# A change to a kernel

A Trainium2 kernel in Tile. Each change is traced through the code before it is run; then its result is given, and at the end why.

## The inputs

From the reference program:

~~~python
kernel_name = 'mk_decoder_preln_d1_seqx_r4_9d57a5'
~~~

The reference program's inputs, by name, type and shape:

~~~text
x: float32 [8, 256, 1024]
ctx_4096: float32 [8, 256, 1024]
L0_attn_Win: float32 [128, 1024]
L0_attn_bin: float32 [128]
L0_attn_ln1_w: float32 [4, 128]
L0_attn_ln1_b: float32 [4, 128]
L0_attn_phz_re: float32 [4, 128]
L0_attn_phz_im: float32 [4, 128]
L0_attn_lc_re: float32 [4, 128]
L0_attn_lc_im: float32 [4, 128]
L0_attn_sc_lin: float32 [4, 128]
L0_attn_ln2_w: float32 [4, 128]
L0_attn_ln2_b: float32 [4, 128]
L0_attn_W1: float32 [4, 512, 128]
L0_attn_b1: float32 [4, 512]
L0_attn_W2: float32 [4, 128, 512]
L0_attn_b2: float32 [4, 128]
L0_attn_lnl_w: float32 [128]
L0_attn_lnl_b: float32 [128]
L0_attn_Wout: float32 [1024, 128]
L0_attn_bout: float32 [1024]
L0_xattn_conv_w: float32 [1, 2, 7]
L0_xattn_bn_gamma: float32 [1]
L0_xattn_bn_beta: float32 [1]
L0_ffn_gate_w: float32 [1024, 8]
L0_ffn_expert_w: float32 [8, 1024, 1024]
~~~

## The kernel

This version passes the check below. Parts that the changes do not touch are left out, as marked.

~~~python
import contextlib
import itertools
from contextlib import ExitStack
import concourse.bass as bass
import concourse.tile as tile
from concourse import mybir
from concourse.masks import make_identity
from concourse._compat import with_exitstack
F32 = mybir.dt.float32
U8 = mybir.dt.uint8
I32 = mybir.dt.int32
AF = mybir.ActivationFunctionType
ALU = mybir.AluOpType
AX = mybir.AxisListType
P = 128
B, S, D = 8, 256, 1024
NT = B * S // P
DEPTH, DIM, DFF = 4, 128, 512
NK = D // P
NCH = 4
CT = 512
E = 8
EPS = 1e-5
TOPC = 154
DROP = S - TOPC
TILES = 4
EARLY = 2
HEADS = 2
MORE = B * S // P - TILES
HELD = 5
LISTED = 26
ALWAYS = 4
BRANCHES = 8
FAR = 1 << 20
SENT = -3.4028234663852886e38
TINY = 1e-30
TAPS = 7
PARTS = 4
GH = B * NK // PARTS
TRIALS = 5
SHARE = -0.2563
REACH = 0.6
SLOPE = 84.0
_COLS = {}
# ... lines 45 to 53 left out
NVEC = _at
@with_exitstack
def decoder_kernel(ctx: ExitStack, tc: tile.TileContext, x_t, x_rows, ctx_t, vecs, win_t, w1_t, w2_t, wout_t,
                   bout, gate_w, expert_w, out):
    nc = tc.nc
    const = ctx.enter_context(tc.tile_pool(name="const", bufs=1))
    until_routed = ctx.enter_context(ExitStack())
    xpool = ctx.enter_context(tc.tile_pool(name="x", bufs=1, side="right"))
    maskp = until_routed.enter_context(tc.tile_pool(name="mask", bufs=1, side="right"))
    statp = until_routed.enter_context(tc.tile_pool(name="stats", bufs=1, side="right"))
    w1p = until_routed.enter_context(tc.tile_pool(name="w1", bufs=1, side="right"))
    until_gates = ctx.enter_context(ExitStack())
    psum = until_gates.enter_context(tc.tile_pool(name="psum", bufs=2, space=bass.MemoryType.PSUM))
    tp_bufs, mm_bufs, st_bufs = 2, 3, 2
    def ps_tp():
        return psum.tile([P, CT], F32, tag="tp", name="ps_tp", bufs=tp_bufs)
    def ps_mm():
        return psum.tile([P, CT], F32, tag="mm", name="ps_mm", bufs=mm_bufs)
    def ps_st():
        return psum.tile([P, CT], F32, tag="st", name="ps_st", bufs=st_bufs)
    psum_cols = until_gates.enter_context(tc.tile_pool(name="psum_cols", bufs=1, space=bass.MemoryType.PSUM))
    shared = psum_cols.tile([P, 16, 32], F32, name="ps_cols")
    places = itertools.cycle(range(16))
    def ps_cols():
        return shared[:, next(places), :]
    ident = const.tile([P, P], F32, name="ident")
    make_identity(nc, ident)
    ones = const.tile([P, P], F32, name="ones")
    nc.gpsimd.memset(ones, 1.0)
    mean_x = const.tile([P, P], F32, name="mean_x")
    nc.gpsimd.memset(mean_x, 1.0 / D)
    mean_w = const.tile([P, 1], F32, name="mean_w")
    nc.gpsimd.memset(mean_w, 1.0 / DIM)
    root = const.tile([P, NT // NCH], F32, name="minus_half")
    nc.gpsimd.memset(root, -0.5)
    center = const.tile([P, P], F32, name="center")
    nc.vector.tensor_scalar(center, ident, 1.0 / DIM, None, ALU.subtract)
    eps_t = const.tile([P, 1], F32, name="eps_t")
    nc.gpsimd.memset(eps_t, EPS)
    upper = const.tile([P, P], F32, name="upper")
# ... lines 94 to 96 left out
    def numbered(name, pattern, n, base=0, step=1, pool=const):
        i = pool.tile([P, n], I32, name=f"{name}_i")
        nc.gpsimd.iota(i, pattern=pattern, base=base, channel_multiplier=step)
        f = pool.tile([P, n], F32, name=name)
        nc.gpsimd.tensor_copy(f, i)
        return f
    token = numbered("token", [[P, NT]], NT, base=P)
    ebase = numbered("ebase", [[TILES * P, E]], E, step=0)
    ejump = numbered("ejump", [[(MORE - TILES) * P, E]], E, base=(E - 1) * TILES * P, step=0)
    dram = ctx.enter_context(tc.tile_pool(name="dram", bufs=1, space=bass.MemoryType.DRAM))
    SLOTS = E * (TILES + MORE) * P
    meta = dram.tile([SLOTS + P, HELD], F32, name="meta")
    x2_rows = dram.tile([P + B * S, D], F32, name="x2_rows")
    vec = const.tile([P, NVEC], F32, name="vec")
    nc.scalar.dma_start(out=vec, in_=vecs)
    gw = const.tile([P, NK, E], F32, name="gw")
    nc.scalar.dma_start(out=gw, in_=gate_w)
    bo = const.tile([P, NK], F32, name="bo")
    nc.scalar.dma_start(out=bo, in_=bout)
    def col(name, i=0):
        at, n = _COLS[name]
        return vec[:, at + i : at + i + 1]
    def cols(name):
        at, n = _COLS[name]
        return vec[:, at : at + n]
    xs = [xpool.tile([P, NK, CT], F32, tag=f"x{c}", name=f"x{c}") for c in range(NCH)]
    mean_of = const.tile([P, NT], F32, name="mean_of")
    inv_std = const.tile([P, NT], F32, name="inv_std")
    def over_features(rs):
        rb = ps_st()
        for q in range(4):
            nc.tensor.transpose(rb[:, q * P : (q + 1) * P], rs[:, q : q + 1].to_broadcast([P, P]), ident)
        return rb
    def after(ins, others, reason):
        for o in others:
            tc.add_manual_dep(ins, o.name, mybir.DependencyInfo(
                mybir.DependencyClass.Sync, mybir.DependencyReason.DATA), reason=reason)
    with ExitStack() as early:
        tkp = early.enter_context(tc.tile_pool(name="topk", bufs=1))
        v = nc.vector
        fails = tkp.tile([P, PARTS], F32, name="fails", bufs=1)
        place = tkp.tile([P, 8], F32, name="place", bufs=1)
        for r in range(8):
            nc.gpsimd.memset(place[:, r : r + 1], float(r + 1))
        power = tkp.tile([P, GH], F32, name="power", bufs=1)
        nc.gpsimd.memset(power, 0.5)
        def signs(n):
            return float(S - 2 * n)
        def load_ctx(hb):
            ctx_h = tkp.tile([P, GH, S], F32, tag="ctx", name="ctx", bufs=2)
            for q in range(GH // 4):
                b, g = divmod(hb * (GH // 4) + q, 2)
                nc.sync.dma_start(out=ctx_h[:, 4 * q : 4 * q + 4, :].rearrange("p j c -> p (j c)"),
                                  in_=ctx_t[b, g])
            return ctx_h
        ctxs = []
        def search(hb):
            ctx_h = ctxs[hb] if hb < len(ctxs) else load_ctx(hb)
            def small(name, n=1, dt=F32):
                shape = [P, GH] if n == 1 else [P, GH, n]
                return tkp.tile(shape, dt, tag=f"tk_{name}", name=f"tk_{name}", bufs=2)
            def pair(name, dt=F32):
                return tkp.tile([P, 2, GH], dt, tag=f"tk_{name}", name=f"tk_{name}", bufs=2)
# ... lines 160 to 166 left out
            ends = tkp.tile([P, 2, 2, GH], F32, tag="tk_ends", name="tk_ends", bufs=2)
# ... lines 168 to 173 left out
            for n in range(TRIALS - 1):
                for i in range(GH):
                    junk = tkp.tile([P, S], F32, tag="tkj", name="tkj")
# ... lines 177 to 195 left out
            for i in range(GH):
                hid = tkp.tile([P, S], F32, tag="hid", name="hid")
# ... lines 198 to 203 left out
            oh, prod = small("oh", 8), small("prod", 8)
            v.tensor_tensor(oh, place.unsqueeze(1).to_broadcast([P, GH, 8]),
                            k.unsqueeze(2).to_broadcast([P, GH, 8]), ALU.is_equal)
            v.tensor_tensor(prod, oh, m8, ALU.mult)
# ... lines 208 to 223 left out
        waiting = [search(hb) for hb in range(PARTS)]
        going = []
        steps = 0
        def advance(n):
            nonlocal steps
            for _ in range(n):
                if waiting and (not going or (len(going) == 1 and steps >= 3)):
                    going.append(waiting.pop(0))
                while going:
                    one = going.pop(0)
                    if next(one, True) is None:
                        going.append(one)
                        break
                    if waiting:
                        going.append(waiting.pop(0))
                steps += 1
        smax = statp.tile([P, 2, B, NK], F32, name="smax")
        ssum = statp.tile([P, 2, B, NK], F32, name="ssum")
        def kept_and_dropped(c):
            for u in range(2):
                b = 2 * c + u
                for k in range(NK):
                    src = xs[c][:, k, u * S : (u + 1) * S]
                    comb = statp.tile([P, 2, S], F32, tag="comb", name="comb", bufs=3)
                    for st, (x0, x1, op) in enumerate(((src, mask[:, b, k, :], ALU.mult),
                                                       (src, comb[:, 0, :], ALU.subtract))):
                        nc.vector.tensor_tensor_reduce(comb[:, st, :], x0, x1, 1.0, SENT, op, ALU.max,
                                                       accum_out=smax[:, st, b, k : k + 1])
                    for st in range(2):
                        nc.scalar.activation(comb[:, st, :], comb[:, st, :], AF.Copy,
                                             accum_out=ssum[:, st, b, k : k + 1])
        def normed_x1(c):
            rb = over_features(inv_std[:, 4 * c : 4 * c + 4])
            for g in range(2):
                o = slice(4 * g, 4 * g + 4)
                nc.vector.tensor_tensor(xs[c][:, o, :], xs[c][:, o, :],
                                        rb.unsqueeze(1).to_broadcast([P, 4, CT]), ALU.mult)
        with ExitStack() as dec:
            wp = dec.enter_context(tc.tile_pool(name="wdec", bufs=1))
            w1 = w1p.tile([P, DEPTH, DFF], F32, name="w1")
            band = w1[:, 0:2, 0 : 3 * P]
            def band_tap(ch, k):
                if k == 0:
                    nc.gpsimd.memset(band[:, ch], 0.0)
                o = P + TAPS // 2 - k
                nc.vector.scalar_tensor_tensor(band[:, ch, o : o + P], ident, col("conv_w", ch * TAPS + k),
                                               band[:, ch, o : o + P], ALU.mult, ALU.add)
            w2 = wp.tile([P, DEPTH, DFF // P, DIM], F32, name="w2")
            win = wp.tile([P, NK, DIM], F32, tag="w_io", name="win")
            b1 = wp.tile([P, DEPTH * 4], F32, name="b1f")
            b2 = wp.tile([P, DEPTH], F32, name="b2f")
            turned_w = wp.tile([P, DEPTH, DIM], F32, name="turned_w")
            h = [wp.tile([P, CT], F32, tag=f"h{c}", name=f"h{c}") for c in range(NCH)]
            turn = wp.tile([P, DEPTH, 2, S], F32, name="turn")
            decay = wp.tile([P, DEPTH], F32, name="decay")
            init_a = wp.tile([P, DEPTH], F32, name="init_a")
            init_b = wp.tile([P, DEPTH], F32, name="init_b")
            lp = dec.enter_context(tc.tile_pool(name="lay", bufs=2))
            def line_tile(name):
                return lp.tile([P, CT], F32, tag="y", name=name, bufs=4)
            def columns_std(cols, out_):
                ve = lp.tile([P, 4], F32, tag="ve", name="ve", bufs=4)
                nc.vector.tensor_scalar(ve, cols[:, 0:4], EPS, None, ALU.add)
                nc.gpsimd.tensor_tensor(out_, ve, root, ALU.pow)
            def wide_inverse_std(src, out_):
                vr = ps_mm()
                for g in range(NK // 2):
                    sq = lp.tile([P, 2, CT], F32, tag="sq", name="sq")
                    nc.scalar.activation(sq, src[:, 2 * g : 2 * g + 2, :], AF.Square)
                    for k in range(2):
                        nc.tensor.matmul(out=vr, lhsT=mean_x, rhs=sq[:, k, :], start=(2 * g + k == 0),
                                         stop=(2 * g + k == NK - 1))
                line = line_tile("line")[0:1, :]
                nc.scalar.copy(line, vr[0:1, :])
                st = ps_cols()
                for q in range(4):
                    nc.tensor.transpose(st[:, q : q + 1], line[:, q * P : (q + 1) * P], ident[0:1, 0:1])
                columns_std(st, out_)
            nc.sync.dma_start(out=win, in_=win_t)
            def load_x(c):
                for g in range(2):
                    o = slice(4 * g, 4 * g + 4)
                    nc.sync.dma_start(out=xs[c][:, o, :], in_=x_t[c, :, o, :])
            rows = []
            def load_rows(c):
                r = maskp.tile([P, CT // P, D], F32, tag="mask", name="rows")
                nc.sync.dma_start(out=r, in_=x_rows[c])
                mv = lp.tile([P, 4, 2], F32, tag="mv", name="mv")
                for q in range(4):
                    st = lp.tile([P, 2, 6], F32, tag="bn", name="bn", bufs=2)
                    for g in range(2):
                        nc.vector.bn_stats(st[:, g, :], r[:, q, g * CT : (g + 1) * CT])
                    nc.vector.bn_aggr(mv[:, q, :], st)
                nc.vector.tensor_copy(mean_of[:, 4 * c : 4 * c + 4], mv[:, :, 0])
                ve = lp.tile([P, 4], F32, tag="ve", name="ve", bufs=4)
                nc.vector.tensor_scalar(ve, mv[:, :, 1], EPS, None, ALU.add)
                rs = lp.tile([P, 4], F32, tag="rs0", name="rs0", bufs=4)
                nc.gpsimd.tensor_tensor(rs, ve, root, ALU.pow)
                rows.append(rs)
            load_rows(0)
            load_x(0)
            ctxs.append(load_ctx(0))
            nc.sync.dma_start(out=w1, in_=w1_t)
            nc.sync.dma_start(out=w2, in_=w2_t)
# ... lines 328 to 330 left out
            load_x(2)
            ctxs.append(load_ctx(1))
            load_rows(3)
            load_x(3)
            zero = tkp.tile([P, S], F32, tag="hid", name="zero")
# ... lines 336 to 339 left out
            mask = maskp.tile([P, B, NK, S], U8, tag="mask", name="mask")
            v = nc.vector
            def small(name):
                return wp.tile([P, DEPTH], F32, tag=f"tab_{name}", name=name)
            powers = []
            def phases(some):
# ... lines 346 to 349 left out
                for m, (pc, ps) in enumerate(powers):
                    n = 1 << m
                    lo, hi = slice(0, n), slice(n, 2 * n)
                    tmp = lp.tile([P, 2, 2, S], F32, tag="mi", name="tab_tmp")
# ... lines 354 to 369 left out
            with tc.high_priority():
# ... lines 371 to 399 left out
                pc, ps = ur, ui
                powers.append((pc, ps))
                for n in range(1, S.bit_length() - 1):
                    c2, s2, q0 = small(f"pc{n}"), small(f"ps{n}"), small(f"pq{n}")
# ... lines 404 to 408 left out
                    pc, ps = c2, s2
                    powers.append((pc, ps))
                phases(slice(0, 1))
                mod = small("mod")
# ... lines 413 to 427 left out
            off = wp.tile([P, NK], F32, name="off")
# ... lines 429 to 435 left out
            omm = lp.tile([P, CT], F32, tag="z", name="omm")
# ... lines 437 to 440 left out
            bin_c = wp.tile([P, 1], F32, name="bin_c")
            v.tensor_copy(bin_c, bp[:, 0:1])
            def start(c):
                hps = ps_tp()
                for k in range(NK):
                    nc.tensor.matmul(out=hps, lhsT=win[:, k, :], rhs=xs[c][:, k, :],
                                     start=(k == 0), stop=(k == NK - 1))
                rb = over_features(rows[c])
                rbs = lp.tile([P, CT], F32, tag="z", name="rbs")
                nc.scalar.copy(rbs, rb)
                v.tensor_tensor(h[c], hps, rbs, ALU.mult)
                nc.scalar.activation(h[c], h[c], AF.Identity, bias=bin_c)
            start(0)
            advance(2)
            t16 = wp.tile([P, 16], F32, name="t16")
# ... lines 456 to 472 left out
            def inverse_std(src):
                sq = line_tile("sq1")
                nc.scalar.activation(sq, src, AF.Square)
                st = ps_cols()
                for q in range(4):
                    nc.tensor.matmul(out=st[:, q : q + 1], lhsT=sq[:, q * P : (q + 1) * P], rhs=mean_w,
                                     start=True, stop=True)
                rs = lp.tile([P, 4], F32, tag="rs", name="rs", bufs=4)
                columns_std(st, rs)
                return over_features(rs)
            def both(v, dims):
                return v.unsqueeze(dims).to_broadcast([P, 2, 2, S])
            def recurrence(l, c):
# ... lines 486 to 490 left out
                mi = lp.tile([P, 2, 2, S], F32, tag="mi", name="mi", bufs=2)
                nc.vector.tensor_tensor(mi, both(s, 1), both(turn[:, l], 2), ALU.mult)
                for a, ini in enumerate((init_a, init_b)):
                    for q in range(2):
                        nc.vector.tensor_tensor_scan(
# ... lines 496 to 499 left out
            def second_norm(l, c, mi):
# ... lines 501 to 509 left out
                z = lp.tile([P, CT], F32, tag="z", name="z")
                nc.vector.tensor_tensor(z, xc, rbs, ALU.mult)
                return xc, z
            def feedforward(l, c, xc, z):
                fs = []
                for f in range(DFF // P):
# ... lines 516 to 518 left out
                    ft = lp.tile([P, CT], F32, tag="f", name="f", bufs=4)
                    nc.scalar.activation(ft, fps, AF.Silu, bias=b1[:, 4 * l + f : 4 * l + f + 1])
                    fs.append(ft)
                for f, ft in enumerate(fs):
                    nc.tensor.matmul(out=xc, lhsT=w2[:, l, f, :], rhs=ft, start=False,
                                     stop=(f == DFF // P - 1), skip_group_check=True)
                nc.scalar.activation(h[c], xc, AF.Identity, bias=b2[:, l : l + 1])
            def put_out(c):
                at_c = slice(4 * c, 4 * c + 4)
                rb = inverse_std(h[c])
                z = lp.tile([P, CT], F32, tag="z", name="z")
                nc.vector.tensor_tensor(z, h[c], rb, ALU.mult)
                mq = ps_cols()
                for q in range(4):
                    nc.tensor.matmul(out=mq[:, q : q + 1], lhsT=z[:, q * P : (q + 1) * P], rhs=wo_mean,
                                     start=True, stop=True)
                mb = over_features(mean_of[:, at_c])
                zm = line_tile("zm")
                v.tensor_tensor(zm, z, mb, ALU.add)
                v.scalar_tensor_tensor(mean_of[:, at_c], mq[:, 0:4], bo_mean, mean_of[:, at_c], ALU.add,
                                       ALU.add)
                for k in range(NK):
                    op = ps_tp()
                    nc.tensor.matmul(out=op, lhsT=wo[:, k, :], rhs=zm, start=True, stop=True)
                    v.scalar_tensor_tensor(xs[c][:, k, :], op, bo[:, k : k + 1], xs[c][:, k, :], ALU.add,
                                           ALU.add)
                wide_inverse_std(xs[c], inv_std[:, at_c])
            def weights_out():
                wo = wp.tile([P, NK, DIM], F32, tag="w_io", name="wo")
# ... lines 548 to 553 left out
                wo_mean = wp.tile([P, 1], F32, name="wo_mean")
# ... lines 555 to 560 left out
                bo_mean = wp.tile([P, 1], F32, name="bo_mean")
                v.tensor_reduce(bo_mean, bp[:, 0:NK], AX.X, ALU.add)
                v.tensor_scalar(bo, bo, bo_mean, None, ALU.subtract)
                for g in range(2):
# ... lines 565 to 568 left out
                    off = lp.tile([P, CT], F32, tag="z", name="off")
# ... lines 570 to 572 left out
                return wo, wo_mean, bo_mean
            cells = [(l, c) for l in range(DEPTH) for c in range(NCH)]
            last = len(cells) - NCH
            scanned, summed = {}, {}
            for n in range(len(cells) + 4):
                if n < len(cells):
                    scanned[n] = recurrence(*cells[n])
                if n == 0:
                    phases(slice(1, DEPTH))
                if n + 1 < NCH:
                    start(n + 1)
                if n == NCH:
                    wo, wo_mean, bo_mean = weights_out()
                if 0 <= n - 1 < len(cells):
# ... lines 587 to 593 left out
                for ch in range(2):
                    for k in range(TAPS):
                        if n == (ch + 1) * NCH + 2 + k // 2:
                            band_tap(ch, k)
                if last <= n - 4:
                    kept_and_dropped(cells[n - 4][1])
        advance(PARTS * (TRIALS + 3))
        bad = tkp.tile([P, 1], F32, name="bad", bufs=1)
# ... lines 602 to 604 left out
        any_ = tkp.tile([1, 1], I32, name="any", bufs=1)
        v.tensor_copy(any_, bp[0:1, 0:1])
        wrong = nc.values_load(any_[0:1, 0:1], min_val=0, max_val=P)
    with tc.If(wrong != 0):
        with tc.tile_pool(name="slow", bufs=2) as tkp:
            for b in range(B):
                for g in range(2):
                    raw = tkp.tile([P, 4, S], F32, tag="raw", name="raw", bufs=1)
                    nc.sync.dma_start(out=raw.rearrange("p j c -> p (j c)"), in_=ctx_t[b, g])
                    t = tkp.tile([P, 4, S], F32, tag="tk", name="tk")
                    nc.scalar.mul(t, raw[:, :, ::-1], -1.0)
                    for j in range(4):
                        w = t[:, j, :]
                        left = DROP
                        while left > 0:
                            m8 = tkp.tile([P, 8], F32, tag="m8", name="m8", bufs=4)
# ... lines 621 to 625 left out
                    nc.vector.tensor_scalar(mask[:, b, 4 * g : 4 * g + 4, :], t[:, :, ::-1], SENT,
                                            None, ALU.is_gt)
        for c in range(NCH):
            kept_and_dropped(c)
    ep = ctx.enter_context(tc.tile_pool(name="route", bufs=2))
    heads = ep.tile([P, HEADS * EARLY], I32, name="heads", bufs=1)
    nc.gpsimd.iota(heads, pattern=[[TILES * P, HEADS], [P, EARLY]], base=0, channel_multiplier=1)
    ROWS = SLOTS // P + 1
    vacant_i = ep.tile([P, ROWS], I32, name="vacant_i", bufs=1)
    nc.gpsimd.iota(vacant_i, pattern=[[1, ROWS]], base=0, channel_multiplier=1)
    vacant = ep.tile([P, ROWS, HELD], F32, name="vacant", bufs=1)
    nc.gpsimd.memset(vacant, 0.0)
    nc.gpsimd.tensor_copy(vacant[:, :, 0], vacant_i)
    past = ep.tile([P, ROWS], F32, name="past", bufs=1)
    for least in (2 * P, P):
        nc.gpsimd.tensor_scalar(past, vacant[:, :, 0], float(least), -float(P), ALU.is_ge, ALU.mult)
        nc.gpsimd.tensor_tensor(vacant[:, :, 0], vacant[:, :, 0], past, ALU.add)
    empty = [nc.scalar.dma_start(out=meta.rearrange("(p r) w -> p r w", p=P), in_=vacant).ins]
    mp = ps_st()
    for k in range(NK):
        nc.tensor.matmul(out=mp[:, 0:E], lhsT=mean_x, rhs=gw[:, k, :], start=(k == 0), stop=(k == NK - 1))
    gwm = ep.tile([P, E], F32, name="gwm", bufs=1)
    nc.vector.tensor_copy(gwm, mp[:, 0:E])
    gwc = ep.tile([P, NK, E], F32, name="gwc", bufs=1)
    nc.vector.tensor_tensor(gwc, gw, gwm.unsqueeze(1).to_broadcast([P, NK, E]), ALU.subtract)
    std = ep.tile([P, NT], F32, name="std", bufs=1)
    nc.vector.reciprocal(std, inv_std)
    sp_ = ctx.enter_context(tc.tile_pool(name="slots", bufs=2))
    with tc.tile_pool(name="xattn", bufs=2) as cp:
        NC = B * NK
        for st, n in ((0, TOPC), (1, DROP)):
            nc.vector.tensor_scalar(ssum[:, st], ssum[:, st], 1.0 / S, S / n, ALU.mult, ALU.mult)
        z_ps = ps_tp()
        zv = z_ps[:, 0:P].rearrange("p (q j) -> p q j", j=NK)
        for ch, src in enumerate((smax, ssum)):
            lines = src.rearrange("p s b j -> p (s b) j")
            nc.tensor.matmul(out=zv, lhsT=band[:, ch, P : 2 * P], rhs=lines, start=(ch == 0), stop=False)
            nc.tensor.matmul(out=zv[:, :, 1:NK], lhsT=band[:, ch, 2 * P :], rhs=lines[:, :, 0 : NK - 1],
# ... lines 664 to 666 left out
        share = cp.tile([P, P], F32, name="share", bufs=1)
        nc.gpsimd.memset(share, 1.0 / (B * D))
        def by_stream(t):
            return t.rearrange("p (s r) -> p s r", s=2)
        def stream_mean(src):
            one = cp.tile([P, 2], F32, tag="one", name="one")
            nc.vector.tensor_reduce(one, by_stream(src), AX.X, ALU.add)
            mp = ps_st()
            nc.tensor.matmul(out=mp[:, 0:2], lhsT=share, rhs=one, start=True, stop=True)
            return mp[:, 0:2]
        got = cp.tile([P, 2], F32, name="got", bufs=1)
        nc.vector.tensor_copy(got, stream_mean(z_ps[:, 0:P]))
        z = cp.tile([P, P], F32, name="zc", bufs=1)
        nc.vector.tensor_tensor(by_stream(z), by_stream(z_ps[:, 0:P]), got.unsqueeze(2).to_broadcast([P, 2, NC]),
                                ALU.subtract)
        zq = cp.tile([P, P], F32, name="zq", bufs=1)
        nc.vector.tensor_tensor(zq, z, z, ALU.mult)
        sd = cp.tile([P, 2], F32, name="bn_sd", bufs=1)
        nc.scalar.activation(sd, stream_mean(zq), AF.Sqrt, bias=eps_t)
        rsd = cp.tile([P, 2], F32, name="bn_rs", bufs=1)
# ... lines 687 to 690 left out
        gT = cp.tile([P, 2, B, NK], F32, name="gT", bufs=1)
        nc.scalar.activation(gT.rearrange("p s b j -> p (s b j)"), z, AF.Sigmoid)
        gd = cp.tile([P, B, NK], F32, name="gd", bufs=1)
        nc.vector.tensor_tensor(gd, gT[:, 0], gT[:, 1], ALU.subtract)
        lg = ep.tile([P, NT, 2 * E], F32, name="lg", bufs=1)
        nc.gpsimd.memset(lg, SENT)
        pay = ep.tile([P, 2, NT, HELD], F32, name="pay", bufs=1)
        for m in range(2):
            nc.vector.tensor_copy(pay[:, m, :, 0], token)
            nc.vector.memset(pay[:, m, :, 4], float(1 - m))
        count = ep.tile([P, E], F32, name="count", bufs=1)
        TC = NT // NCH
        def grid(name, bufs=2):
            return ep.tile([P, TC, E], F32, tag=name, name=name, bufs=bufs)
        def over_experts(v):
            return v.unsqueeze(2).to_broadcast([P, TC, E])
        scatters = []
        paid = []
        written = [[] for c in range(NCH)]
        def route(c, before):
            at_c = slice(TC * c, TC * c + TC)
            mv = ep.tile([P, TC, 2], F32, tag="ts_mv", name="ts_mv")
            lrow = ps_st()
            for k in range(NK):
                nc.tensor.matmul(out=lrow[0:E, :], lhsT=gwc[:, k, :], rhs=xs[c][:, k, :], start=(k == 0),
                                 stop=(k == NK - 1))
            lline = ep.tile([E, CT], F32, tag="lline", name="lline")
            nc.scalar.copy(lline, lrow[0:E, :])
            lt = ps_st()
            for q in range(TC):
                o = slice(q * P, (q + 1) * P)
                nc.tensor.transpose(lt[:, q * E : (q + 1) * E], lline[:, o], ident[0:E, 0:E])
            nc.vector.tensor_copy(lg[:, at_c, 0:E], lt[:, 0 : TC * E].rearrange("p (q e) -> p q e", q=TC))
            m8 = ep.tile([P, TC, 8], F32, tag="top8", name="top8")
            left = ep.tile([P, TC, 2 * E], F32, tag="leftover", name="leftover")
            df, wt, sel = grid("df"), grid("wt"), grid("sel")
            for q in range(TC):
                nc.vector.max(m8[:, q, :], lg[:, TC * c + q, 0:E])
            nc.vector.tensor_tensor(df, lg[:, at_c, 0:E], m8[:, :, 0:1].to_broadcast([P, TC, E]),
                                    ALU.subtract)
            nc.vector.memset(m8[:, :, 2:8], SENT)
# ... lines 732 to 735 left out
            for q in range(TC):
                o = slice(q * E, (q + 1) * E)
                first = before is None
                nc.tensor.matmul(out=rank[:, o], lhsT=upper, rhs=sel[:, q, :], start=True, stop=first)
                if not first:
                    nc.tensor.matmul(out=rank[:, o], lhsT=ones, rhs=before, start=False, stop=True)
                upto = ep.tile([P, E], F32, tag="upto", name="upto", bufs=6)
                if first:
                    nc.vector.tensor_copy(upto, sel[:, q, :])
                else:
                    nc.vector.tensor_tensor(upto, before, sel[:, q, :], ALU.add)
                before = upto
            rank = rank[:, 0 : TC * E].rearrange("p (q e) -> p q e", q=TC)
            slot, key = grid("slot"), grid("key")
            by_e = ebase.unsqueeze(1).to_broadcast([P, TC, E])
            nc.vector.scalar_tensor_tensor(slot, rank, float(TILES * P),
                                           ejump.unsqueeze(1).to_broadcast([P, TC, E]), ALU.is_ge, ALU.mult)
            nc.vector.tensor_tensor(slot, slot, rank, ALU.add)
            nc.vector.tensor_tensor(slot, slot, by_e, ALU.add)
            nc.vector.tensor_scalar(key, sel, -float(FAR), float(FAR), ALU.mult, ALU.add)
            nc.vector.tensor_tensor(key, key, by_e, ALU.add)
            low = ep.tile([P, TC], F32, tag="low", name="low")
# ... lines 758 to 762 left out
            def of_both(m, which, what):
                prod = grid("prod")
                nc.vector.tensor_tensor(prod, which, what, ALU.mult)
                got = ep.tile([P, TC], F32, tag=f"got{m}", name=f"got{m}")
                nc.vector.tensor_reduce(got, prod, AX.X, ALU.add)
                return got
            for m, which in enumerate((isa, isb)):
                at = ep.tile([P, TC], I32, tag=f"at{m}", name=f"at{m}", bufs=NCH)
                nc.vector.tensor_copy(at, of_both(m, which, slot))
                places.append(at)
            for q in range(TC):
                i = TC * c + q
                o = slice(q * P, (q + 1) * P)
                row = ep.tile([P, D], F32, tag="row", name="row", bufs=6)
                st = ep.tile([P, 2, 6], F32, tag="ts_st", name="ts_st", bufs=4)
                for g in range(2):
                    pt = ps_tp()
                    for k in range(4):
                        nc.tensor.transpose(pt[:, k * P : (k + 1) * P], xs[c][:, 4 * g + k, o], ident)
                    nc.scalar.activation(row[:, g * CT : (g + 1) * CT], pt, AF.Identity,
                                         bias=mean_of[:, i : i + 1])
                    stats = nc.vector.bn_stats(st[:, g, :], row[:, g * CT : (g + 1) * CT]).ins
                    if c == NCH - 1:
                        after(stats, paid, "the closing tiles' payload goes first")
                nc.vector.bn_aggr(mv[:, q, :], st)
                written[c].append(nc.sync.dma_start(out=x2_rows[(i + 1) * P : (i + 2) * P, :], in_=row).ins)
            with tc.high_priority() if c == NCH - 2 else contextlib.nullcontext():
                rs = ep.tile([P, TC], F32, tag="ts_rs", name="ts_rs")
                nc.vector.tensor_scalar(rs, mv[:, :, 1], EPS, None, ALU.add)
                nc.gpsimd.tensor_tensor(rs, rs, root, ALU.pow)
                nm = ep.tile([P, TC], F32, tag="ts_nm", name="ts_nm")
                nc.vector.scalar_tensor_tensor(nm, mv[:, :, 0], -1.0, rs, ALU.mult, ALU.mult)
                for m, what in enumerate((rs, nm)):
                    nc.vector.tensor_copy(pay[:, :, at_c, 2 + m], what.unsqueeze(1).to_broadcast([P, 2, TC]))
                nc.vector.tensor_tensor(df, df, over_experts(rs), ALU.mult)
                nc.scalar.activation(df, df, AF.Exp)
                nc.vector.tensor_tensor(wt, sel, df, ALU.mult)
                tot = ep.tile([P, TC], F32, tag="tot", name="tot")
                nc.vector.tensor_reduce(tot, wt, AX.X, ALU.add)
                nc.vector.reciprocal(tot, tot)
                nc.vector.tensor_tensor(wt, wt, over_experts(tot), ALU.mult)
                for m, which in enumerate((isa, isb)):
                    paid[:] = [nc.vector.tensor_copy(pay[:, m, at_c, 1], of_both(2 + m, which, wt)).ins]
            for q in range(TC):
                for m, at in enumerate(places):
                    move = nc.gpsimd.indirect_dma_start(
                        out=meta, out_offset=bass.IndirectOffsetOnAxis(ap=at[:, q : q + 1], axis=0),
                        in_=pay[:, m, TC * c + q, :], in_offset=None, bounds_check=SLOTS - 1,
                        oob_is_err=False).ins
                    for other in scatters:
                        tc.declare_no_dep(move, other, reason="distinct slots")
                    after(move, empty, "vacant first")
                    scatters.append(move)
                    written[c].append(move)
            return before
        until_gates.close()
        tp_bufs, mm_bufs, st_bufs = 3, 2, 3
        psum = ctx.enter_context(tc.tile_pool(name="psum_rows", bufs=2, space=bass.MemoryType.PSUM))
        def gated(c):
            sb = over_features(std[:, TC * c : TC * c + TC])
            for u in range(2):
                b = 2 * c + u
                for g in range(2):
                    gate = cp.tile([P, 4, S], F32, tag="gate", name="gate", bufs=4)
# ... lines 827 to 834 left out
        before = None
        gated(0)
        for c in range(NCH):
            if c + 1 < NCH:
                gated(c + 1)
            before = route(c, before)
            total = ps_st()
            if c == NCH - 2:
                nc.tensor.matmul(out=total[:, 0:E], lhsT=ones, rhs=before, start=True, stop=True)
                spare = ep.tile([P, E], F32, name="spare", bufs=1)
                nc.vector.tensor_scalar(spare, total[:, 0:E], -1.0 / P, float(EARLY), ALU.mult, ALU.add)
                upto = ep.tile([P, E], F32, name="upto_spare", bufs=1)
                nc.vector.scalar_tensor_tensor(upto, spare, 0.0, before, ALU.max, ALU.add)
# ... lines 848 to 851 left out
    wpool = ctx.enter_context(tc.tile_pool(name="wnext", bufs=1))
    tb = ctx.enter_context(tc.tile_pool(name="list", bufs=1))
    holders = itertools.cycle([(xpool, ("x0", "x1")), (xpool, ("x2", "x3"))])
    def weight_tiles(holder=None):
        pool, tags = holder or next(holders)
        return [pool.tile([P, NK, CT], F32, tag=tag, name=f"w_{tag}") for tag in tags]
    def load_weights(e):
        ws = weight_tiles()
        for g, w in enumerate(ws):
            for kh in range(2):
                h = NK // 2
                nc.sync.dma_start(
                    out=w[:, kh * h : (kh + 1) * h, :],
                    in_=expert_w[e, kh * h * P : (kh + 1) * h * P, g * CT : (g + 1) * CT].rearrange(
                        "(k p) o -> p k o", p=P))
        return [[ws[g][:, k, :] for g in range(2)] for k in range(NK)]
    def gather_weights(rows, holder=None):
        ws = weight_tiles(holder)
        by_k = []
        for k in range(NK):
            w = ws[k // 4][:, 2 * (k % 4) : 2 * (k % 4) + 2, :]
            nc.gpsimd.indirect_dma_start(
                out=w.rearrange("p g o -> p (g o)"), out_offset=None,
                in_=expert_w.rearrange("e k o -> (e k) o"),
                in_offset=bass.IndirectOffsetOnAxis(ap=rows[:, k : k + 1], axis=0),
                bounds_check=E * D - 1)
            by_k.append([w[:, g, :] for g in range(2)])
        return by_k
    def not_after(ins, others):
        for o in others:
            tc.declare_no_dep(ins, o, reason="tokens and slots of other chunks")
    ROWS_THEN = P + (NCH - 1) * CT
    def gathered(token, tag="src", bufs=4, apart=(), into=None):
        src = sp_.tile([P, D], F32, tag=tag, name="src", bufs=bufs)
        read = nc.gpsimd.indirect_dma_start(
            out=src, out_offset=None, in_=x2_rows[0:ROWS_THEN, :] if apart else x2_rows,
            in_offset=bass.IndirectOffsetOnAxis(ap=token, axis=0),
            bounds_check=(ROWS_THEN if apart else P + B * S) - 1).ins
        not_after(read, apart)
        if into is not None:
            into.append(src)
            return read
        return src
    def apply(ws, src, token, held, apart=()):
        weight, scale, shift, first = held
        xn = sp_.tile([P, D], F32, tag="xn", name="xn", bufs=2)
        nc.scalar.activation(xn, src, AF.Identity, bias=shift, scale=scale)
        y = sp_.tile([P, D], F32, tag="y", name="y", bufs=3)
        nc.scalar.mul(y, src, first)
        xT = sp_.tile([P, D], F32, tag="xT", name="xT", bufs=2)
        for g in range(2):
            tp = ps_tp()
            for k in range(4):
                kk = 4 * g + k
                nc.tensor.transpose(tp[:, k * P : (k + 1) * P], xn[:, kk * P : (kk + 1) * P], ident)
            if g == 0:
                nc.scalar.copy(xT[:, 0:CT], tp)
            else:
                nc.vector.tensor_copy(xT[:, CT:D], tp)
        for g in range(2):
            op = ps_mm()
            for k in range(NK):
                nc.tensor.matmul(out=op, lhsT=xT[:, k * P : (k + 1) * P], rhs=ws[k][g], start=(k == 0),
                                 stop=(k == NK - 1))
            o = slice(g * CT, (g + 1) * CT)
            nc.vector.scalar_tensor_tensor(y[:, o], op, weight, y[:, o], ALU.mult, ALU.add)
        added = nc.gpsimd.indirect_dma_start(
            out=out[0:ROWS_THEN, :] if apart else out,
            out_offset=bass.IndirectOffsetOnAxis(ap=token, axis=0), in_=y, in_offset=None,
            bounds_check=(ROWS_THEN if apart else P + B * S) - 1, compute_op=ALU.add).ins
        not_after(added, apart)
    v = nc.vector
    def tokens_of(slot, apart=(), behind=()):
        got = sp_.tile([P, HELD], F32, tag="got", name="got", bufs=EARLY * HEADS + ALWAYS + 2)
        read = nc.gpsimd.indirect_dma_start(
            out=got, out_offset=None, in_=meta, in_offset=bass.IndirectOffsetOnAxis(ap=slot, axis=0),
            bounds_check=SLOTS + P - 1).ins
        not_after(read, apart)
        after(read, [m for m in scatters if m not in apart], "slots filled")
        after(read, behind, "another tile's rows first")
        token = sp_.tile([P, 1], I32, tag="token", name="token_x", bufs=EARLY * HEADS + ALWAYS + 2)
        v.tensor_copy(token, got[:, 0:1])
        return token, [got[:, m : m + 1] for m in range(1, HELD)]
    latest = written[NCH - 1]
    slots_, rows_of, asked = [], [], []
    for n in range(HEADS * EARLY):
        slots_.append(tokens_of(heads[:, n : n + 1], latest, asked[n - 2 : n - 1] if n > 1 else ()))
        if n > 0:
            asked.append(gathered(slots_[n - 1][0], apart=latest, into=rows_of))
    gathered(slots_[-1][0], apart=latest, into=rows_of)
    early = [(n // EARLY, job, src) for n, (job, src) in enumerate(zip(slots_, rows_of))]
    head_ws = [load_weights(e) for e in range(HEADS)]
    for e, job, src in early:
        apply(head_ws[e], src, *job, apart=latest)
    FIRST = E * TILES
    filled = ep.tile([FIRST, P, HELD], F32, name="filled", bufs=1)
    fetch = nc.sync.dma_start(out=filled, in_=meta[0 : FIRST * P].rearrange("(j p) w -> j p w", p=P)).ins
    after(fetch, scatters, "slots filled")
    tp = ps_st()
    for m in range(HELD):
        nc.tensor.transpose(tp[:, m * FIRST : (m + 1) * FIRST], filled[:, :, m], ident[0:FIRST, 0:FIRST])
    to = ep.tile([P, FIRST], I32, name="to", bufs=1)
    v.tensor_copy(to, tp[:, 0:FIRST])
    held = ep.tile([P, HELD - 1, FIRST], F32, name="held", bufs=1)
    v.tensor_copy(held.rearrange("p m j -> p (m j)"), tp[:, FIRST : HELD * FIRST])
    AHEAD = 3
    jobs = [(to[:, j : j + 1], [held[:, m, j : j + 1] for m in range(HELD - 1)]) for j in range(FIRST)]
    order = []
    for e in [HEADS - 1] + list(range(HEADS, E)) + list(range(HEADS - 1)):
        order += [(e, j) for j in range(e * TILES + (EARLY if e < HEADS else 0), (e + 1) * TILES)]
        m = e - (E - ALWAYS)
        if 0 <= m < ALWAYS:
            order.append((E + m, FIRST + m))
    srcs = [gathered(jobs[j][0]) for e, j in order[:AHEAD]]
    expert = numbered("expert", [[1, E], [0, MORE]], E * MORE, step=0, pool=tb)
    further = numbered("further", [[1, E * MORE]], E * MORE, base=-MORE * E, step=0, pool=tb)
# ... lines 968 to 971 left out
    M = E * MORE
    some = tb.tile([P, E, MORE], F32, name="some")
    v.tensor_tensor(some, count.unsqueeze(2).to_broadcast([P, E, MORE]),
                    limit.unsqueeze(1).to_broadcast([P, E, MORE]), ALU.is_gt)
    some = some.rearrange("p e i -> p (e i)")
    number = tb.tile([P, M], F32, name="number")
    v.tensor_tensor_scan(number, ones[:, 0:1].to_broadcast([P, M]), some, 0.0, ALU.mult, ALU.add)
    length = tb.tile([P, 1], I32, name="length")
    v.tensor_copy(length, number[:, M - 1 : M])
    found = tb.tile([P, 2, LISTED], F32, name="found")
    for m, what in enumerate((further, expert)):
        which = tb.tile([P, M], F32, name=f"which{m}")
        v.tensor_tensor(which, some, what, ALU.mult)
        for h in range(2):
            n = LISTED // 2
            part = slice(h * n, (h + 1) * n)
            hit = tb.tile([P, n, M], F32, tag="hit", name="hit")
            v.tensor_tensor(hit, number.unsqueeze(1).to_broadcast([P, n, M]),
                            listed[:, part].unsqueeze(2).to_broadcast([P, n, M]), ALU.is_equal)
            v.tensor_tensor(hit, hit, which.unsqueeze(1).to_broadcast([P, n, M]), ALU.mult)
            v.tensor_reduce(found[:, m, part], hit, AX.X, ALU.add)
    at = tb.tile([P, LISTED], F32, name="at")
    v.scalar_tensor_tensor(at, found[:, 0, :], float(P), lane, ALU.mult, ALU.add)
    v.tensor_scalar(at, at, float(SLOTS), None, ALU.add)
    slots = tb.tile([P, LISTED], I32, name="slots")
    v.tensor_copy(slots, at)
    rowf = tb.tile([P, LISTED, NK], F32, name="rowf")
    v.scalar_tensor_tensor(rowf, found[:, 1, :].unsqueeze(2).to_broadcast([P, LISTED, NK]), float(D),
                           feature.rearrange("p (j k) -> p j k", k=NK), ALU.mult, ALU.add)
    rows = tb.tile([P, LISTED, NK], I32, name="rows")
    v.tensor_copy(rows, rowf)
    for m in range(ALWAYS):
        jobs.append(tokens_of(slots[:, m : m + 1]))
    ws, holds = head_ws[HEADS - 1], HEADS - 1
    for n, (e, j) in enumerate(order):
        if holds != e:
            ws = load_weights(e) if e < E else gather_weights(rows[:, e - E, :])
            holds = e
        if n + AHEAD < len(order):
            srcs.append(gathered(jobs[order[n + AHEAD][1]][0]))
        apply(ws, srcs[n], *jobs[j])
    def fetched(slot, row, holder=None, place=("src", 4)):
        token, held = tokens_of(slot)
        ws = gather_weights(row, holder)
        return ws, gathered(token, *place), token, held
    ready = fetched(slots[:, ALWAYS : ALWAYS + 1], rows[:, ALWAYS, :], (wpool, ("next0", "next1")), ("src_next", 1))
    n = nc.values_load(length[0:1, 0:1], min_val=0, max_val=LISTED)
    with ExitStack() as nest:
        for m in range(ALWAYS, BRANCHES):
            nest.enter_context(tc.If(n > m))
            apply(*(ready if m == ALWAYS else fetched(slots[:, m : m + 1], rows[:, m, :])))
        nest.enter_context(tc.If(n > BRANCHES))
        with tc.For_i(BRANCHES, LISTED) as m:
            slot = tb.tile([P, 1], I32, tag="slot1", name="slot1")
            v.tensor_copy(slot, slots[:, bass.ds(m, 1)])
            row = tb.tile([P, NK], I32, tag="row1", name="row1")
            v.tensor_copy(row, rows[:, bass.ds(m, 1), :].rearrange("p a k -> p (a k)"))
            apply(*fetched(slot, row))
def _laid_out(i):
    import numpy as np
# ... lines 1032 to 1034 left out
    def put(name, value):
        at, n = _COLS[name]
        vec[:, at : at + n] = value
# ... lines 1038 to 1047 left out
    return {
        "x_t": i["x"].reshape(NCH, CT, NK, P).transpose(0, 3, 2, 1),
        "x_rows": i["x"].reshape(NCH, CT // P, P, D).transpose(0, 2, 1, 3),
        "ctx_t": ctx_t.reshape(B, 2, P, 4 * S),
        "vecs": vec,
# ... lines 1053 to 1060 left out
def kernel(**inputs):
# ... lines 1062 to 1068 left out
    for name, a in _laid_out(inputs).items():
        a = _np.ascontiguousarray(a)
        arrays[f"in_{name}_dram"] = a
        args.append(nc.dram_tensor(f"in_{name}_dram", a.shape, _mybir.dt.from_np(a.dtype), kind="ExternalInput").ap())
    args.append(nc.dram_tensor("out_0_dram", (B * S + P, D), F32, kind="ExternalOutput").ap())
# ... lines 1074 to 1078 left out
~~~

## The check

Each version is built for the chip and then run in the instruction-level simulator with its race detector on. The run must end, and the outputs must be finite and agree with the reference within bounds. A version can fail by a data race, a semaphore race, a deadlock, NaN or inf, wrong values, a read of memory that it has not written, or a refusal by the build. The simulator fills memory that was never written with NaN and refuses most reads of bytes that still belong to an earlier tile. Tile gives a tile its slot at its first write; tiles of one tag take their slots in the order in which the code first writes them, while other ready work may be reordered; a deadlock over slots is found when the kernel is built.

## Change 1, to the kernel above

~~~diff
--- before.py
+++ after.py
@@ -892,7 +892,7 @@
             into.append(src)
             return read
         return src
-    def apply(ws, src, token, held, apart=()):
+    def apply(ws, src, token, held, apart=(), halves=None):
         weight, scale, shift, first = held
         xn = sp_.tile([P, D], F32, tag="xn", name="xn", bufs=2)
         nc.scalar.activation(xn, src, AF.Identity, bias=shift, scale=scale)
@@ -915,6 +915,13 @@
                                  stop=(k == NK - 1))
             o = slice(g * CT, (g + 1) * CT)
             nc.vector.scalar_tensor_tensor(y[:, o], op, weight, y[:, o], ALU.mult, ALU.add)
+            if halves is not None:
+                nc.gpsimd.indirect_dma_start(
+                    out=out.rearrange("n (g o) -> (n g) o", g=2),
+                    out_offset=bass.IndirectOffsetOnAxis(ap=halves[:, g : g + 1], axis=0), in_=y[:, o],
+                    in_offset=None, bounds_check=2 * (P + B * S) - 1, compute_op=ALU.add)
+        if halves is not None:
+            return
         added = nc.gpsimd.indirect_dma_start(
             out=out[0:ROWS_THEN, :] if apart else out,
             out_offset=bass.IndirectOffsetOnAxis(ap=token, axis=0), in_=y, in_offset=None,
@@ -1013,7 +1020,10 @@
     def fetched(slot, row, holder=None, place=("src", 4)):
         token, held = tokens_of(slot)
         ws = gather_weights(row, holder)
-        return ws, gathered(token, *place), token, held
+        halves = sp_.tile([P, 2], I32, tag="halves", name="halves")
+        for g in range(2):
+            v.tensor_scalar(halves[:, g : g + 1], token, 2, g, ALU.mult, ALU.add)
+        return ws, gathered(token, *place), token, held, (), halves
     ready = fetched(slots[:, ALWAYS : ALWAYS + 1], rows[:, ALWAYS, :], (wpool, ("next0", "next1")), ("src_next", 1))
     n = nc.values_load(length[0:1, 0:1], min_val=0, max_val=LISTED)
     with ExitStack() as nest:
~~~

### Trace

1. The diff, in order.
 - Hunk 1: `apply` gains `halves=None`. Only the signature changes.
 - Hunk 2: inside `for g in range(2)`, when `halves` is given, an accumulating indirect DMA of `y[:, o]` (512 columns) goes into `out` viewed as `(n g) o`, with index `halves[:, g : g + 1]` and bound `2 * (P + B * S) - 1`. After the loop an early return skips the whole-row add.
 - Hunk 3: `fetched` takes an I32 `[P, 2]` tile, tag `halves`, pool `sp_` (`bufs=2`), fills it by two `tensor_scalar` instructions, and returns six values.

2. Who passes `halves`? The returned tuple is `ws, gathered(...), token, held, (), halves`, and the parameters are `ws, src, token, held, apart, halves`. The positions agree. The users of `fetched` are `ready`, the branches m = 5, 6, 7 and the `For_i` body, all through `apply(*...)`. The early jobs and the `order` loop pass no `halves` and keep the old path, including `not_after(added, apart)`. On the new path `apart` is `()`, so the skipped `not_after` would have declared nothing.

3. Index arithmetic. `out` has B*S+P = 2176 rows of D = 1024 floats. Viewed as `(n g) o` with g=2 it has 4352 rows of 512. Row 2n+g covers elements 1024n+512g up to the next 512. For token 0 the indices are 0 and 1. For token 1000 they are 2000 and 2001, which are elements 1024000..1024511 and 1024512..1025023 of the flat tensor, exactly row 1000. For the last token, 2175, they are 4350 and 4351. The bound is 2*2176-1 = 4351. Column half g=0 comes from `y[:, 0:512]` and g=1 from `y[:, 512:1024]`, so source and destination halves match.

4. Does the computation of `halves` stay exact? `token` is I32, written by `v.tensor_copy(token, got[:, 0:1])` in `tokens_of` before use. The Trainium skill's Vector engine page says integers are converted to fp32, exact below 2^24; 4351 is far below. `mult` by 2 then `add` g gives 2t and 2t+1. The immediates are Python integers where this kernel mostly writes floats. As an fp32 immediate each is exact; the operands are both in SBUF and both I32, with one tensor input. How the builder encodes an integer immediate is not printed, which leaves a small residue.

5. Are indices unique within one DMA? Repeated indices would lose additions. Filled slots come from `route`, whose ranking is partly left out; each slot there holds one token of one expert, and the whole-row add needed the same uniqueness. Vacant rows: ROWS = SLOTS//P+1, with SLOTS = 8*16*128 = 16384, so ROWS = 129. Row s = 129p+r starts as p+r, at most 127+128 = 255. The pass with least 256 changes nothing; the pass with least 128 subtracts 128 once. The value is s mod 128, so 128 successive slots receive distinct tokens 0..127. In a partly filled tile the real tokens are `token` values from 128 upward (`base=P`), distinct from the scratch ones. With t distinct, 2t+g at fixed g is distinct. This closes for each of the two DMAs.

6. Can the two DMAs of one tile interfere? Half 0 touches only even view rows and half 1 only odd ones: no byte is shared. Against the previous tile's add, an accumulate that overlaps another accumulate of the same bytes would lose data. Both name `out`, the same DRAM tensor, and no `declare_no_dep` covers the new instructions. Tile's access tracking therefore places a write-after-write wait between them, and between the new writes and the last `added` of the `order` loop. A contiguous reshape leaves the byte range whole, so the overlap is still visible to it.

7. Is `y` read too early or overwritten? For g=0, `nc.scalar.mul(y, src, first)` fills all of y, then `scalar_tensor_tensor(y[:, o], op, weight, y[:, o], ...)` rewrites columns 0..511, then the DMA reads those columns: a tracked read after write. While it is in flight, the g=1 instruction writes columns 512..1023, disjoint bytes. The slot of `y` (`bufs=3`) is released only after all accessors, both DMAs included.

8. Offset operand form: `halves[:, g : g + 1]` is a `[P, 1]` column of an I32 tile, the same form as `rows[:, k : k + 1]` in `gather_weights`. Source `y[:, o]` is 128 partitions of 2 KiB contiguous. Accumulation needs the GpSimd queue, and that is the issuer, so engine and feature fit the skill's DMA page. There is no cast, F32 to F32.

9. Slots of tag `halves`, two of them. `ready` takes slot 0 before the conditionals. m = 4 consumes it. m = 5 writes slot 1, m = 6 takes slot 0, whose readers were the two DMAs of m = 4, earlier in the code. m = 7 takes slot 1 after m = 5's DMAs. The loop body then takes slot 0, whose last readers belong to m = 6. Would any wait point forward? At m = 6 the release depends on instructions of an enclosing, already issued branch, so no cycle appears. Both columns are written before `apply` starts. The `ready` tile is written outside `tc.If(n > m)`, so it is defined whenever the branch is taken.

10. Inside `For_i(BRANCHES, LISTED)` the tile is written each trip from that trip's `token` and read by that trip's DMAs; the back edge is a full barrier by default. Nothing is carried between trips.

11. Neighbours and space. The `halves` instructions follow `tokens_of` on VectorE and depend on `token`, another engine instruction, so the semaphore is Tile's. The tile is 8 bytes per partition, two slots, small even with padding; the total cannot be formed from the printed lines. PSUM is untouched.

12. Weighing. No fault was found. The riskiest new access is the accumulating write into the half-row view of `out`, beside its sibling and the previous tile's add. It closes by `halves` = 2t+g with distinct t, and by the tracked dependency on `out`. The residue is the integer immediates and builder handling of the reshaped output. The forecast is a pass.

Verdict before the run: it passes the check (chance of passing: 84 in 100).

### Result

The version deadlocked.

~~~text
DeadlockException: Deadlock detected!
Tile halves_9733 (needed by I-9700, BassTileConditionalBlock from kernel.py::1029) is waiting for a slot of tag 'halves' (without tag= or offset=, a tile's tag is its name) of pool 'slots' (bufs=2); only 1 of that tag's slots is held (by halves_9635), but this control-flow block can't start until as many are free as its body uses.
If the tiles on a line above must be live at the same time, raise bufs= for their tag or give some of them another tag.
  line 1084, in kernel: with _tile.TileContext(nc) as tc:
~~~

## Trying a fix

The message says that the conditional block cannot start until it has the free `halves` slots its body uses; the tag has 2, and `halves_9635` holds 1. Hunk 3 sets this off: `ready = fetched(...)` writes a `halves` tile before `tc.If(n > m)`, and its readers are the DMAs of `apply` for m = 4, inside that block. The body itself takes four: m = 5, 6, 7 and the loop. The nested block for m = 5 therefore wants both slots, while the held one is released only after the enclosing block for m = 4 ends. One repair is to keep the tile carried in out of the body's tag. The kernel does so for weights (`next0`, `next1`) and rows (`src_next`); `got` and `token_x` have 10 slots against one held and four used. A tag of its own needs no guess at how many slots suffice.

~~~diff
--- before.py
+++ after.py
@@ -1021,5 +1021,6 @@
         token, held = tokens_of(slot)
         ws = gather_weights(row, holder)
-        halves = sp_.tile([P, 2], I32, tag="halves", name="halves")
+        halves = sp_.tile([P, 2], I32, tag="halves" if holder is None else "halves_next", name="halves",
+                          bufs=2 if holder is None else 1)
         for g in range(2):
             v.tensor_scalar(halves[:, g : g + 1], token, 2, g, ALU.mult, ALU.add)
~~~

Only `ready` passes a `holder`, so its tile goes to `halves_next`, which no body tile asks for. Both `halves` slots are then free at the block's start, as with `xn`, also at two slots and reused there. The cost is one small tile more in `slots`, whose total cannot be formed from the printed lines. A second fault could still show in the half-row accumulates into the reshaped `out`, which the deadlock kept from running. A pass is likelier. Chance of passing: 86 in 100.

The patched version passed the check.

The run confirms that a tag of its own for the carried tile ends the wait, and that no later fault shows in the check. The printed lines do not tell whether the drawn inputs give an `n` above 4, so the pass alone does not show that the half-row accumulates inside the block were executed. The patched version was not run on a chip. The patch cures the fault for the check, keeps the whole change and costs one small tile. Another place to mend, not tried here, is the tag's `bufs`, sized with room for the body's four tiles beside the carried one, as `got` and `token_x` are.

## Why change 1 failed

The deciding rule comes from the message: this control-flow block can't start until as many `halves` slots are free as its body uses, so the slot held from before by the tile that m = 4 reads cannot be counted on for the tiles of m = 5, 6, 7 and the loop. Before the change, the whole-row add took `token` as its index, whose tag has slots to spare, and the rows and weights that `ready` carries into the block had tags of their own.

On a chip. The build stops while the instructions are being ordered, so no program exists and nothing reaches a chip.

The trace in hindsight. Step 9 went wrong. It handed the two slots round one tile at a time ("m = 6 takes slot 0, whose readers were the two DMAs of m = 4") and called the release part of "an enclosing, already issued branch, so no cycle appears". That assumed the block could start with its slots not yet free. Step 9 itself noted that the `ready` tile is written outside the `If`, yet used this only to show that the tile was defined.

The printed code showed how values that cross the boundary are provided for. `got` and `token` carry `bufs=EARLY * HEADS + ALWAYS + 2`, and `ready` passes `("src_next", 1)` and `(wpool, ("next0", "next1"))`. Of the `sp_` tiles that `ready` carries across, `halves` alone had the pool's default of two and no separate tag.

Step 12 then ranked the write into `out` as the main risk and never weighed slots. The index arithmetic of steps 3 to 5 stands on recount; that filled slots hold distinct tokens rests in part on the left-out lines of `route`.

To carry over. When a change adds a tile that is written before a Tile control-flow block and read only outside that block, in an enclosing block or after it, and the block's body writes the same tag, count every slot so held plus the slots the whole nested body uses against `bufs`, because the block must have the slots its body uses before it starts, and a slot held that way is not one of them.
